# A change to a kernel

A Trainium2 kernel in raw Bass. Each change is traced through the code before it is run; then its result is given, and at the end why.

## The inputs

The reference program's inputs, by name, type and shape:

~~~text
x: float32 [16, 112, 256]
ctx_1024: float32 [16, 375, 256]
L0_xattn_Wq: float32 [256, 256]
L0_xattn_bq: float32 [256]
L0_xattn_Wk: float32 [256, 256]
L0_xattn_bk: float32 [256]
L0_xattn_Wv: float32 [256, 256]
L0_xattn_bv: float32 [256]
L0_xattn_Wo: float32 [256, 256]
L0_xattn_bo: float32 [256]
L0_ffn_classifier_weight: float32 [40, 256]
L0_ffn_e_score_correction_bias: float32 [40]
L0_ffn_gate_up_proj: float32 [40, 256, 256]
L0_ffn_down_proj: float32 [32, 256, 128]
L1_xattn_Wq: float32 [256, 256]
L1_xattn_bq: float32 [256]
L1_xattn_Wk: float32 [256, 256]
L1_xattn_bk: float32 [256]
L1_xattn_Wv: float32 [256, 256]
L1_xattn_bv: float32 [256]
L1_xattn_Wp: float32 [256, 256]
L1_xattn_bp: float32 [256]
L1_ffn_w_gate: float32 [704, 256]
L1_ffn_w_up: float32 [704, 256]
L1_ffn_w_down: float32 [256, 704]
~~~

## The kernel

This version passes the check below. Parts that the changes do not touch are left out, as marked.

~~~python
import numpy as np
import concourse.bass as bass
from concourse import mybir
from contextlib import ExitStack
F32 = mybir.dt.float32
F16 = mybir.dt.float16
U32 = mybir.dt.uint32
ALU = mybir.AluOpType
ACT = mybir.ActivationFunctionType
AX_X = mybir.AxisListType.X
B, S, D = 16, 112, 256
M = 375
KC = 125
NJ = M // KC
H, HD = 16, 16
C2 = D // 128
PAIRS = H // 2
GT, GI = 4, 4
ER, EZ, TOPK, EI = 32, 8, 6, 128
ET = ER + EZ
ESCALE = 2.5
CH = 4
CB = B // CH
CT = CB * S
FI = 704
FCH = [128] * 5 + [64]
EPS = 1e-5
PRED = 1.0 - 2.0 ** -22
MAGIC = 1.5 * 2.0 ** 22
class Chain:
    def __init__(self, eng, sem):
        self.eng, self.sem, self.base, self.i, self.per, self.k = eng, sem, 0, None, 0, 0
    def enter(self, i, per):
        self.i, self.per, self.k = i, per, 0
    def leave(self, trips):
        assert self.k == self.per, f"{self.k} links in a pass, not {self.per}"
        self.base += trips * self.per
        self.i, self.k = None, 0
    def link(self, ins):
        ins.then_inc(self.sem, 1)
        self.k += 1
        if self.i is None:
            self.base += 1
            self.k = 0
            self.eng.wait_ge(self.sem, self.base)
        else:
            self.eng.wait_ge(self.sem, self.i * self.per + (self.base + self.k))
def build(nc, x, ctxT, attn, wc, ebias, wgu, wdn, fg, fu, fd, out):
    ctx = ExitStack()
    with ctx:
        def sb(name, shape, dt=F32):
            return ctx.enter_context(nc.sbuf_tensor(name, shape, dt))
        def sem(name):
            return ctx.enter_context(nc.semaphore(name))
        kscr = nc.dram_tensor("kscr", (B, 2, D, M), F16, kind="Internal").ap()
        qscr = nc.dram_tensor("qscr", (B, 2, D, S), F16, kind="Internal").ap()
        X = sb("X", [S, B * D])
# ... lines 58 to 79 left out
        Vx = [sb(f"Vx{p}", [128, NJ, H, 32]) for p in (0, 1)]
        Pr = [sb(f"Pr{p}", [128, NJ, H, S]) for p in (0, 1)]
        ext = sb("ext", [128, H])
        mm16 = sb("mm16", [128, 2 * H], F16)
# ... lines 84 to 87 left out
        On = sb("On", [128, C2, S])
        xT2 = sb("xT2", [128, C2, B * S])
        wc_sb = sb("wc_sb", [128, C2, ET])
        eb_sb = sb("eb_sb", [128, ET])
        W = sb("W", [128, B * ET])
        rt = sb("rt", [128, 8, ET])
        r8 = sb("r8", [128, 8])
        rs = sb("rs", [128, 4])
        wgu_sb = [sb(f"wgu{p}", [128, C2, 2 * EI]) for p in (0, 1)]
        wdn_sb = [sb(f"wdn{p}", [128, D]) for p in (0, 1)]
        gs = [sb(f"gs{p}", [128, CT]) for p in (0, 1)]
        hE = [sb(f"hE{p}", [128, CT]) for p in (0, 1)]
        wraw = sb("wraw", [128, 6 * D])
        fgT = sb("fgT", [128, C2, FI])
        fuT = sb("fuT", [128, C2, FI])
        fdT = sb("fdT", [128, 6, D])
        sg = sb("sg", [128, FI])
        hf = sb("hf", [128, FI])
        qh = sb("qh", [128, FI])
        xq = sb("xq", [128, D])
        xqT = sb("xqT", [128, C2, S])
        hT = sb("hT", [128, 6, S])
        rc6 = sb("rc6", [128, 96])
        amax = sb("amax", [128, 96])
        sc6 = sb("sc6", [128, 96])
        spare = Pr[0][:, :, :, :].rearrange("r j h q -> r (j h q)")
        qr, qc, wqu = (spare[:, 6 * D * n:6 * D * (n + 1)] for n in range(3))
        ps = ctx.enter_context(nc.psum_tensor("ps", [128, 8, 512], F32))
        s_w = sem("s_w")
        s_id = sem("s_id")
        s_ms = sem("s_ms")
        s_dch = sem("s_dch")
        s_mv = sem("s_mv")
# ... lines 121 to 130 left out
        s_vm, s_ve = sem("s_vm"), sem("s_ve")
        s_st, s_ex = sem("s_st"), sem("s_ex")
        s_av, s_on, s_ym, s_y = sem("s_av"), sem("s_on"), sem("s_ym"), sem("s_y")
        s_oe, s_to, s_oq, s_tn = sem("s_oe"), sem("s_to"), sem("s_oq"), sem("s_tn")
        s_rxn, s_rt, s_rxT, s_lg, s_lx, s_re = (sem(n) for n in ("s_rxn", "s_rt", "s_rxT", "s_lg", "s_lx", "s_re"))
        s_rT2, s_xe = sem("s_rT2"), sem("s_xe")
        s_ew = [sem(f"s_ew{p}") for p in (0, 1)]
        s_gu, s_si, s_he, s_yd, s_ya = (sem(n) for n in ("s_gu", "s_si", "s_he", "s_yd", "s_ya"))
        s_fw = sem("s_fw")
        s_fq, s_ft, s_fe = sem("s_fq"), sem("s_ft"), sem("s_fe")
        s_zm = sem("s_zm")
        s_zx, s_zt, s_zT = sem("s_zx"), sem("s_zt"), sem("s_zT")
        s_zg, s_zs, s_zh, s_zht, s_zhT, s_zd, s_zy = (sem(n) for n in (
            "s_zg", "s_zs", "s_zh", "s_zht", "s_zhT", "s_zd", "s_zy"))
        s_out = sem("s_out")
        block = ctx.enter_context(nc.Block())
        NW = 16 * (2 * 7 + 1 + 2)
        def kslot(s):
            return (0, 0, 1)[s]
        def qslot(s):
            return (0, 1, 0)[s]
        @block.sync
        def _(sp):
            for par in (0, 1):
                sp.sem_inc(s_kst[par], 16)
            sp.dma_start(X[:, :].rearrange("q (b d) -> q b d", b=B), x.rearrange("b q d -> q b d")).then_inc(s_w, 16)
            for l in (0, 1):
                a = attn[l]
                for dst, src in ((wq[l], a["wq"]), (wk[l], a["wk"]), (wv[l], a["wv"]), (wo[l], a["wo"])):
                    sp.dma_start(dst[:, :, :], src.rearrange("(c p) o -> p c o", p=128)).then_inc(s_w, 16)
                sp.dma_start(bqk[l][:, :], a["bqk"]).then_inc(s_w, 16)
                sp.dma_start(bv_sb[l][:, :], a["bv"]).then_inc(s_w, 16)
                sp.dma_start(bo_sb[l][:, :], a["bo"]).then_inc(s_w, 16)
            sp.dma_start(wc_sb[:, :, :], wc.rearrange("(c p) o -> p c o", p=128)).then_inc(s_w, 16)
            sp.dma_start(eb_sb[:, :], ebias.partition_broadcast(128)).then_inc(s_w, 16)
            for l in (0, 1):
                def load_ctx(b, par):
                    sp.dma_start(ctx_sb[par][:, :, :],
                                 ctxT[bass.ds(b, 1)].rearrange("b (c p) m -> p (b c) m", p=128)).then_inc(s_ctx[par], 16)
                def store_split(b, n, par):
                    for s_part in (s_kh, s_kl, s_qh, s_ql):
                        sp.wait_ge(s_part, n)
                    sp.dma_start(kscr[bass.ds(b, 1)].rearrange("b s (c p) m -> p (b s c) m", p=128),
                                 ksp[par][:, :, :, :].rearrange("p s c m -> p (s c) m")).then_inc(s_kst[par], 16)
                    sp.dma_start(qscr[bass.ds(b, 1)].rearrange("b s (c p) m -> p (b s c) m", p=128),
                                 qsp[par][:, :, :, :].rearrange("p s c m -> p (s c) m")).then_inc(s_kst[par], 16)
                if l == 1:
                    sp.wait_ge(s_moe, 1)
                for par in (0, 1):
                    load_ctx(par, par)
                with sp.Fori(0, B // 2 - 1) as i:
                    for par in (0, 1):
                        n = i * 2 + (B * l + par + 2)
# ... lines 184 to 190 left out
                def load_kq(b, par):
                    sp.dma_start(ctx_sb[par][:, :, :],
                                 ctxT[bass.ds(b, 1)].rearrange("b (c p) m -> p (b c) m", p=128)).then_inc(s_vc[par], 16)
                    for s in range(3):
                        kd = kscr[bass.ds(b, 1), kslot(s)].rearrange("b (p r) m -> r (b p) m", r=32)
                        sp.dma_start(Kp[par][32 * s:32 * s + 32, :, :], kd).then_inc(s_kq[par], 16)
                        for a in (0, 1):
                            qd = qscr[bass.ds(b, 1), qslot(s)].rearrange("b (p a r) m -> a r (b p) m", a=2, r=HD)[a]
                            r0 = 32 * s + HD * a
                            sp.dma_start(Qz[par][r0:r0 + HD, :, a, :], qd).then_inc(s_kq[par], 16)
                sp.wait_ge(s_mv, 7)
                def flatten(g, par):
                    sp.wait_ge(s_mT, g + 1)
                    for part in (0, 1):
                        sp.dma_start(Qz[par][96 + part:97 + part, :, :, :].rearrange("o p a q -> o (p a) q"),
                                     mT[H * part:H * part + H, :]).then_inc(s_fl, 16)
                load_kq(0, 0)
                load_kq(1, 1)
                flatten(B * l, 0)
                with sp.Fori(0, B // 2 - 1) as i:
                    for par in (0, 1):
                        flatten(i * 2 + (B * l + par + 1), 1 - par)
                        sp.wait_ge(s_av, i * 2 + (B * l + par + 3))
                        load_kq(i * 2 + (par + 2), par)
                flatten(B * l + B - 1, 1)
                if l == 0:
                    with sp.Fori(0, ER // 2) as i:
                        for par in (0, 1):
                            sp.wait_ge(s_yd, i * (2 * CH) + (CH * (par + 1)))
                            e = i * 2 + par
                            sp.dma_start(wgu_sb[par][:, :, :], wgu[bass.ds(e, 1)].rearrange(
                                "e (c p) o -> p (e c) o", p=128)).then_inc(s_ew[par], 16)
                            sp.dma_start(wdn_sb[par][:, :], wdn[bass.ds(e, 1)].rearrange(
                                "e p o -> p (e o)")).then_inc(s_ew[par], 16)
            for n, w in enumerate((fg, fu)):
                if n >= 1:
                    sp.wait_ge(s_fq, n)
                sp.dma_start(wraw[:, 0:5 * D].rearrange("p (t d) -> p t d", d=D),
                             w[0:640, :].rearrange("(t p) d -> p t d", p=128)).then_inc(s_fw, 16)
                sp.dma_start(wraw[0:64, 5 * D:6 * D], w[640:704, :]).then_inc(s_fw, 16)
            sp.wait_ge(s_fq, 2)
            sp.dma_start(wraw[:, 0:2 * FI].rearrange("p (t d) -> p t d", d=FI),
                         fd.rearrange("(t p) d -> p t d", p=128)).then_inc(s_fw, 16)
            with sp.Fori(0, B) as i:
                sp.wait_ge(s_zy, i + 1)
                sp.dma_start(out[bass.ds(i, 1)].rearrange("b q d -> q (b d)"), X[:, bass.ds(i * D, D)]).then_inc(s_out, 16)
            sp.wait_ge(s_out, 16 * B)
        @block.gpsimd
        def _(pool):
            nc.gpsimd.memset(ones[:, :], 1.0).then_inc(s_ms, 1)
            nc.gpsimd.memset(ident[:, :], 0.0).then_inc(s_id, 1)
            nc.gpsimd.memset(ident16[:, :], 0.0).then_inc(s_id, 1)
            pool.wait_ge(s_id, 2)
            for m in (ident, ident16):
                nc.gpsimd.affine_select(out=m[:, :], in_=m[:, :], compare_op=ALU.not_equal, fill=1.0, base=0,
                                        pattern=[[-1, 128]], channel_multiplier=1).then_inc(s_id, 1)
        @block.tensor
        def _(pe):
            mm = nc.tensor.matmul
            pe.wait_ge(s_w, NW)
            pe.wait_ge(s_id, 4)
            pe.wait_ge(s_ms, 1)
            pe.wait_ge(s_mv, 7)
            pe.sem_inc(s_km, 1)
            for start in (s_tx, s_kh, s_kl, s_qh, s_ql, s_oq, s_y, s_rT2):
                pe.sem_inc(start, 1)
            pe.sem_inc(s_av, 2)
            pe.sem_inc(s_mx, 2)
            pe.sem_inc(s_ex, 2)
            for l in (0, 1):
                g0 = B * l
                if l == 1:
                    pe.wait_ge(s_moe, 1)
                with pe.Fori(0, B // 2) as i:
                    for par in (0, 1):
                        n = i * 2 + (g0 + par + 1)
# ... lines 267 to 288 left out
                def score_rows(g, par, h):
                    pe.wait_ge(s_mx, g * H + (h + 1))
                    last = mm(ps[0:S, h % 2, 0:M], Qz[par][0:96, h // 2, h % 2, :], Kp[par][0:96, h // 2, :],
                              start=True, stop=True)
                    last.then_inc(s_sq, 1)
                def score_cols(g, par, t, j):
                    k = NJ * t + j
                    pe.wait_ge(s_ex, g * (NJ * GT) + (k + 1))
                    for u in (0, 1):
                        p = 2 * t + u
                        last = mm(ps[0:KC, 2 + k % 2, u * 2 * S:(u + 1) * 2 * S], Kp[par][0:98, p, j * KC:(j + 1) * KC],
                                  Qz[par][0:98, p, :, :].rearrange("r a q -> r (a q)"), start=True, stop=True)
                    last.then_inc(s_st, 1)
                def sum_values(g, par, t):
                    pe.wait_ge(s_ex, g * (NJ * GT) + (NJ * (t + 1) + 2))
                    if t == 0:
                        pe.wait_ge(s_ve, g * 2 + 2)
                        pe.wait_ge(s_oq, g + 1)
                    for j in range(NJ):
                        for q in range(GI):
                            h = GI * t + q
                            last = mm(ps[32 * q:32 * q + 32, 4, t * S:(t + 1) * S], Vx[par][0:KC, j, h, :],
                                      Pr[par][0:KC, j, h, :], start=(j == 0), stop=(j == NJ - 1))
                    if t == GT - 1:
                        last.then_inc(s_av, 1)
                def turn_sums(g):
                    pe.wait_ge(s_oe, g + 1)
                    for t in range(GT):
                        last = nc.tensor.transpose(ps[0:S, 4, 128 * t:128 * t + 128], Ot[:, t, :], ident[:, :])
                    last.then_inc(s_to, 1)
                def turn_values(g):
                    pe.wait_ge(s_oq, g + 2)
                    pe.wait_ge(s_y, g + 1)
                    for c in range(C2):
                        last = nc.tensor.transpose(ps[:, 7, D + S * c:D + S * (c + 1)], Oq[0:S, 128 * c:128 * c + 128],
                                                   ident[0:S, 0:S])
                    last.then_inc(s_tn, 1)
                def turn_maxima(g):
                    pe.wait_ge(s_mm, g + 1)
                    nc.tensor.transpose(ps[0:2 * H, 6, 256:256 + S // 2].bitcast(F16), mm16[0:S, :],
                                        ident16[0:S, 0:S]).then_inc(s_mt, 1)
                def project_values(g, par, n2):
                    pe.wait_ge(s_vc[par], n2)
                    pe.wait_ge(s_mT, g + 1)
                    for j in range(NJ):
                        for c in range(C2):
                            last = mm(ps[0:KC, 5 + j // 2, (j % 2) * D:(j % 2 + 1) * D],
                                      ctx_sb[par][:, c, j * KC:(j + 1) * KC], wv[l][:, c, :],
                                      start=(c == 0), stop=(c == C2 - 1))
                    last.then_inc(s_vm, 1)
                def project_out(g):
                    pe.wait_ge(s_on, g + 1)
                    mm(ps[0:S, 7, 0:D], ones[0:1, 0:S], bo_sb[l][0:1, :], start=True, stop=False)
                    for c in range(C2):
                        last = mm(ps[0:S, 7, 0:D], On[:, c, :], wo[l][:, c, :], start=False, stop=(c == C2 - 1))
                    last.then_inc(s_ym, 1)
# ... lines 345 to 373 left out
                with pe.Fori(0, B // 2 - 1) as i:
                    batch(i * 2 + (g0 + 1), 1, True, True, i * 16 + 16 * (half + 2))
                    batch(i * 2 + (g0 + 2), 0, True, True, i * 16 + 16 * (half + 2))
                batch(g0 + B - 1, 1, True, False, None)
                turn_values(g0 + B - 1)
                project_out(g0 + B - 1)
                if l == 0:
                    with pe.Fori(0, B // 2) as i:
                        for par in (0, 1):
                            n = i * 2 + (par + 1)
# ... lines 384 to 388 left out
                            last.then_inc(s_rt, 1)
                            pe.wait_ge(s_rxT, n)
                            for c in range(C2):
                                last = mm(ps[0:S, 2 + par, 0:ET], xT[par][:, c, :], wc_sb[:, c, :],
                                          start=(c == 0), stop=(c == C2 - 1))
                            last.then_inc(s_lg, 1)
                    pe.wait_ge(s_re, B)
                    pe.wait_ge(s_rT2, B + 1)
                    pe.sem_inc(s_yd, 2 * CH)
                    pe.sem_inc(s_he, 2)
                    def up(n, par, c):
                        k = c % 2
                        for half_, bank in ((0, 0), (1, 2)):
                            for q in range(C2):
                                last = mm(ps[:, bank + k, 0:CT], wgu_sb[par][:, q, EI * half_:EI * half_ + EI],
                                          xT2[:, q, c * CT:(c + 1) * CT], start=(q == 0), stop=(q == C2 - 1))
                        last.then_inc(s_gu, 1)
                    def down(n, par, c):
                        k = c % 2
                        pe.wait_ge(s_he, n + 3)
                        pe.wait_ge(s_ya, n + 1)
                        for v in range(CB):
                            last = mm(ps[0:S, 4 + 2 * k + v // 2, (v % 2) * D:(v % 2 + 1) * D],
                                      hE[k][:, v * S:(v + 1) * S], wdn_sb[par][:, :], start=True, stop=True)
                        last.then_inc(s_yd, 1)
                    with pe.Fori(0, ER // 2) as i:
                        for par in (0, 1):
                            pe.wait_ge(s_ew[par], i * 32 + 32)
                            for c in range(CH):
                                n = i * (2 * CH) + (par * CH + c)
                                pe.wait_ge(s_he, n + 1)
                                up(n, par, c)
                                if c >= 1:
                                    down(i * (2 * CH) + (par * CH + c - 1), par, c - 1)
                            down(i * (2 * CH) + (par * CH + CH - 1), par, CH - 1)
            k = 0
            for w, dst in ((0, fgT), (1, fuT), (2, fdT)):
                pe.wait_ge(s_fq, w + 1)
                for a in range(6 if w < 2 else 2):
                    for c in range(C2 if w < 2 else 6):
                        if k >= 2:
# ... lines 430 to 451 left out
            def ffn_down(i):
                pe.wait_ge(s_zh, i + 1)
                for c in range(6):
                    last = nc.tensor.transpose(ps[0:FCH[c], 5 + c // 3, (c % 3) * S:(c % 3 + 1) * S],
                                               qh[0:S, 128 * c:128 * c + FCH[c]], ident[0:S, 0:S])
                last.then_inc(s_zht, 1)
                pe.wait_ge(s_zhT, i * 3 + 3)
                for c in range(6):
                    last = mm(ps[0:S, 7, 0:D], hT[0:FCH[c], c, :], fdT[0:FCH[c], c, :], start=(c == 0), stop=(c == 5))
                last.then_inc(s_zd, 1)
# ... lines 462 to 467 left out
        def _(act):
            A = nc.scalar.activation
            for l in (0, 1):
                g0 = B * l
                if l == 0:
                    act.wait_ge(s_w, NW)
                else:
                    act.wait_ge(s_moe, 1)
                with act.Fori(0, B // 2) as i:
                    for par in (0, 1):
                        n = i * 2 + (g0 + par + 1)
                        act.wait_ge(s_tx, n + 1)
                        A(xT[par][:, :, :].rearrange("p c q -> p (c q)"), ps[:, 6 + par, 0:C2 * S], ACT.Copy).then_inc(s_xT, 1)
                        act.wait_ge(s_km, n + 1)
                        act.wait_ge(s_kst[par], i * 32 + (32 * (B // 2 * l) + 16))
                        for m in range(C2):
                            last = A(ksp[par][:, 0, m, :], ps[:, 2 * par + m, 0:M], ACT.Identity, bias=bqk[l][:, 2 + m:3 + m])
                        last.then_inc(s_kh, 1)
                        act.wait_ge(s_qm, n)
                        for m in range(C2):
                            last = A(qsp[par][:, 0, m, :], ps[:, 4 + par, m * S:(m + 1) * S], ACT.Identity,
# ... lines 489 to 491 left out
                def exps(g, par, t):
                    for j in range(NJ):
                        k = NJ * t + j
                        act.wait_ge(s_st, g * (NJ * GT) + (k + 1))
                        A(Pr[par][0:KC, j, GI * t:GI * t + GI, :].rearrange("r h q -> r (h q)"),
                          ps[0:KC, 2 + k % 2, 0:GI * S], ACT.Exp, scale=scale).then_inc(s_ex, 1)
                def values_out(g, par):
                    act.wait_ge(s_vm, g + 1)
                    A(Vx[par][0:KC, 0:2, :, 0:HD],
                      ps[0:KC, 5, :].rearrange("r (j h d) -> r j h d", j=2, d=HD), ACT.Copy).then_inc(s_ve, 1)
                    A(Vx[par][0:KC, 2, :, 0:HD], ps[0:KC, 6, 0:D].rearrange("r (h d) -> r h d", d=HD),
                      ACT.Copy).then_inc(s_ve, 1)
                def values_turned(g):
                    act.wait_ge(s_tn, g + 1)
                    for c in range(C2):
                        last = A(On[:, c, :], ps[:, 7, D + S * c:D + S * (c + 1)], ACT.Identity, bias=bv_sb[l][:, c:c + 1])
                    last.then_inc(s_on, 1)
                def batch(g, par, prev, more):
                    act.wait_ge(s_av, g + 1)
                    for t in range(GT):
                        exps(g, par, t)
                        if prev and t == 0:
                            values_turned(g - 1)
                    act.wait_ge(s_av, g + 3)
                    A(Ot[:, :, :].rearrange("r t q -> r (t q)"), ps[:, 4, 0:GT * S], ACT.Copy).then_inc(s_oe, 1)
                    if more:
                        values_out(g + 1, 1 - par)
                values_out(g0, 0)
                batch(g0, 0, False, True)
                with act.Fori(0, B // 2 - 1) as i:
                    batch(i * 2 + (g0 + 1), 1, True, True)
                    batch(i * 2 + (g0 + 2), 0, True, True)
                batch(g0 + B - 1, 1, True, False)
                values_turned(g0 + B - 1)
                if l == 0:
                    with act.Fori(0, B // 2) as i:
                        for par in (0, 1):
                            n = i * 2 + (par + 1)
                            act.wait_ge(s_rt, n)
                            A(xT[par][:, :, :].rearrange("p c q -> p (c q)"), ps[:, par, 0:C2 * S], ACT.Copy).then_inc(s_rxT, 1)
                            for c in range(C2):
                                last = A(xT2[:, c, bass.ds((i * 2 + par) * S, S)], ps[:, par, c * S:(c + 1) * S], ACT.Copy)
                            last.then_inc(s_rT2, 1)
                            act.wait_ge(s_lx, n)
                            A(rt[0:S, 1, :], rt[0:S, 0, :], ACT.Exp).then_inc(s_xe, 1)
                    with act.Fori(0, ER // 2) as i:
                        for c2 in range(2 * CH):
                            n = i * (2 * CH) + c2
                            k = c2 % 2
                            act.wait_ge(s_gu, n + 1)
                            act.wait_ge(s_he, n + 1)
                            A(gs[k][:, :], ps[:, k, 0:CT], ACT.Silu).then_inc(s_si, 1)
            k = 0
            for w, dst in ((0, fgT), (1, fuT), (2, fdT)):
                for a in range(6 if w < 2 else 2):
                    for c in range(C2 if w < 2 else 6):
                        act.wait_ge(s_ft, k + 1)
                        if w < 2:
                            o, r, n = dst[:, c, 128 * a:128 * a + FCH[a]], 128, FCH[a]
# ... lines 551 to 554 left out
            def gate(i):
                act.wait_ge(s_zt, i + 1)
                A(xqT[:, :, :].rearrange("p c q -> p (c q)"), ps[:, 4, 0:C2 * S], ACT.Copy).then_inc(s_zT, 1)
                act.wait_ge(s_zg, i + 1)
                A(sg[0:S, :].rearrange("p (a b) -> p a b", a=2), ps[0:S, 0:2, 0:FI // 2], ACT.Silu).then_inc(s_zs, 1)
            def turned(i):
                act.wait_ge(s_zht, i + 1)
                A(hT[:, 0:3, :].rearrange("p c q -> p (c q)"), ps[:, 5, 0:3 * S], ACT.Copy).then_inc(s_zhT, 1)
                A(hT[:, 3:5, :].rearrange("p c q -> p (c q)"), ps[:, 6, 0:2 * S], ACT.Copy).then_inc(s_zhT, 1)
                A(hT[0:64, 5, :], ps[0:64, 6, 2 * S:3 * S], ACT.Copy).then_inc(s_zhT, 1)
# ... lines 565 to 570 left out
        def _(dve):
            V = nc.vector
            ch = Chain(dve, s_dch)
            def hold():
                V.memset(junk[:, :], 0.0)
# ... lines 576 to 593 left out
            def layer_norm(b, dst):
                return V.tensor_scalar(dst[0:S, :], X[:, bass.ds(b * D, D)], mv[0:S, bass.ds(b * 2, 1)],
                                       rstd[0:S, bass.ds(b, 1)], ALU.subtract, ALU.mult)
# ... lines 597 to 616 left out
            dve.wait_ge(s_mv, 7)
            dve.wait_ge(s_w, NW)
            for l in (0, 1):
                g0 = B * l
                norms()
                def split_low(n, par):
                    dve.wait_ge(s_kh, n + 1)
                    for m in range(C2):
                        last = V.scalar_tensor_tensor(ksp[par][:, 1, m, :], ps[:, 2 * par + m, 0:M],
                                                      bqk[l][:, 2 + m:3 + m], ksp[par][:, 0, m, :], ALU.add, ALU.subtract)
                    last.then_inc(s_kl, 1)
                    dve.wait_ge(s_qh, n + 1)
                    for m in range(C2):
                        last = V.scalar_tensor_tensor(qsp[par][:, 1, m, :], ps[:, 4 + par, m * S:(m + 1) * S],
                                                      bqk[l][:, m:m + 1], qsp[par][:, 0, m, :], ALU.add, ALU.subtract)
                    last.then_inc(s_ql, 1)
# ... lines 633 to 644 left out
                def maxima(g, h0, h1):
                    for h in range(h0, h1):
                        dve.wait_ge(s_sq, g * H + (h + 1))
                        V.tensor_reduce(ext[0:S, h:h + 1], ps[0:S, h % 2, 0:M], AX_X, red).then_inc(s_mx, 1)
                def maxima_out(g):
                    dve.wait_ge(s_mx, g * H + (H + 2))
                    ch.link(V.tensor_scalar(mm16[0:S, 0:H], ext[0:S, :], -1.0, None, ALU.mult))
                    V.scalar_tensor_tensor(mm16[0:S, H:2 * H], ext[0:S, :], -1.0, mm16[0:S, 0:H],
                                           ALU.mult, ALU.subtract).then_inc(s_mm, 1)
                    dve.wait_ge(s_mt, g + 1)
                    if not (isinstance(g, int) and g == 0):
                        dve.wait_ge(s_fl, g * 32)
                    V.tensor_copy(mT[0:2 * H, :], ps[0:2 * H, 6, 256:256 + S // 2].bitcast(F16)).then_inc(s_mT, 1)
                def normalise(g):
                    dve.wait_ge(s_to, g + 1)
                    sums = ps[0:S, 4, :].rearrange("q (h e) -> q h e", e=32)
                    ch.link(V.reciprocal(den[0:S, :], sums[:, :, HD]))
                    V.tensor_tensor(Oq[0:S, :].rearrange("q (h d) -> q h d", d=HD), sums[:, :, 0:HD],
                                    den[0:S, :].rearrange("q (h o) -> q h o", o=1).broadcast_to([S, H, HD]),
                                    ALU.mult).then_inc(s_oq, 1)
                def residual(g, b):
                    dve.wait_ge(s_ym, g + 1)
                    xb = X[:, bass.ds(b * D, D)]
                    V.tensor_tensor(xb, xb, ps[0:S, 7, 0:D], ALU.add).then_inc(s_y, 1)
                def batch(g, b, prev, more):
                    if prev:
                        normalise(g - 1)
                    if more:
                        maxima(g + 1, 0, 10)
                    if prev:
                        residual(g - 1, b - 1)
                    if more:
                        maxima(g + 1, 10, H)
                        maxima_out(g + 1)
# ... lines 679 to 690 left out
                if l == 0:
                    norms()
                    with dve.Fori(0, B // 2) as i:
                        ch.enter(i, 2 * 20)
                        for par in (0, 1):
# ... lines 696 to 699 left out
                            ch.link(V.tensor_reduce(rs[0:S, 0:1], ps[0:S, 2 + par, 0:ET], AX_X, ALU.max))
                            V.tensor_scalar(lg, ps[0:S, 2 + par, 0:ET], rs[0:S, 0:1], None, ALU.subtract).then_inc(s_lx, 1)
                            dve.wait_ge(s_xe, n)
                            ch.link(V.tensor_reduce(rs[0:S, 1:2], p_, AX_X, ALU.add))
# ... lines 704 to 709 left out
                            ch.link(V.tensor_scalar(gt, bi, least, None, ALU.is_gt))
                            ch.link(V.tensor_reduce(rs[0:S, 2:3], gt, AX_X, ALU.add))
                            ch.link(V.tensor_scalar(eq, bi, least, None, ALU.is_equal))
                            src, step = eq, 1
                            while step < ET:
                                dst = (cu, c2)[(step.bit_length() - 1) % 2]
                                V.tensor_copy(dst[:, 0:step], src[:, 0:step])
                                ch.link(V.tensor_tensor(dst[:, step:ET], src[:, step:ET], src[:, 0:ET - step], ALU.add))
                                src, step = dst, 2 * step
                            ch.link(V.tensor_scalar(cu, src, rs[0:S, 2:3], float(TOPK), ALU.add, ALU.is_le))
                            ch.link(V.tensor_tensor(eq, eq, cu, ALU.mult))
                            ch.link(V.tensor_tensor(mk, gt, eq, ALU.add))
                            wb = W[0:S, bass.ds((i * 2 + par) * ET, ET)]
                            ch.link(V.scalar_tensor_tensor(wb, p_, ESCALE, mk, ALU.mult, ALU.mult))
                            ch.link(V.tensor_reduce(rs[0:S, 2:3], W[0:S, bass.ds((i * 2 + par) * ET + ER, EZ)], AX_X, ALU.add))
                            xb = X[:, bass.ds((i * 2 + par) * D, D)]
                            V.scalar_tensor_tensor(xb, xn[par][0:S, :], rs[0:S, 2:3], xb, ALU.mult, ALU.add).then_inc(s_re, 1)
                            dve.wait_ge(s_re, n)
                    ch.leave(B // 2)
                    def add_experts(n, e, c):
                        k = c % 2
                        dve.wait_ge(s_yd, n + (1 + 2 * CH))
                        for v in range(CB):
                            b = CB * c + v
                            xb = X[:, b * D:(b + 1) * D]
                            last = V.scalar_tensor_tensor(xb, ps[0:S, 4 + 2 * k + v // 2, (v % 2) * D:(v % 2 + 1) * D],
                                                          W[0:S, bass.ds(e + b * ET, 1)], xb, ALU.mult, ALU.add)
                        last.then_inc(s_ya, 1)
                    dve.sem_inc(s_ya, 2)
                    with dve.Fori(0, ER // 2) as i:
                        for par in (0, 1):
                            for c in range(CH):
                                n = i * (2 * CH) + (par * CH + c)
                                k = c % 2
                                dve.wait_ge(s_si, n + 1)
                                dve.wait_ge(s_yd, n + (2 * CH - 1))
                                V.tensor_tensor(hE[k][:, :], gs[k][:, :], ps[:, 2 + k, 0:CT], ALU.mult).then_inc(s_he, 1)
                                if c >= 1:
                                    add_experts(i * (2 * CH) + (par * CH + c - 1), i * 2 + par, c - 1)
                            add_experts(i * (2 * CH) + (par * CH + CH - 1), i * 2 + par, CH - 1)
                    dve.wait_ge(s_ya, ER * CH + 2)
                    V.memset(rs[:, 3:4], 0.0).then_inc(s_moe, 1)
            for w in range(3):
                dve.wait_ge(s_fw, (32, 64, 80)[w])
                if w >= 1:
                    dve.wait_ge(s_ft, (0, 12, 24)[w])
                quantise(128, wraw, wqu, (96, 96, 88)[w]).then_inc(s_fq, 1)
            dve.wait_ge(s_fe, 36)
            def quantise_x(i):
                ch.link(layer_norm(i, xn[0]))
                if not (isinstance(i, int) and i == 0):
                    dve.wait_ge(s_zt, i)
                quantise(S, xn[0], xq, D // 16).then_inc(s_zx, 1)
            def ffn(i, more):
                dve.wait_ge(s_zs, i + 1)
                hm = V.tensor_tensor(hf[0:S, :].rearrange("p (a b) -> p a b", a=2),
                                     sg[0:S, :].rearrange("p (a b) -> p a b", a=2), ps[0:S, 2:4, 0:FI // 2], ALU.mult)
                hm.then_inc(s_zm, 1)
                dve.wait_ge(s_zm, i + 1)
                quantise(S, hf, qh, FI // 16).then_inc(s_zh, 1)
                if more:
                    quantise_x(i + 2)
                dve.wait_ge(s_zd, i + 1)
                xb = X[:, bass.ds(i * D, D)]
                V.tensor_tensor(xb, xb, ps[0:S, 7, 0:D], ALU.add).then_inc(s_zy, 1)
            norms()
            quantise_x(0)
# ... lines 777 to 783 left out
def kernel(**inputs):
# ... lines 785 to 788 left out
    def give(name, a):
        a = np.ascontiguousarray(a)
        arrays[name] = a
        return nc.dram_tensor(name, a.shape, mybir.dt.from_np(a.dtype), kind="ExternalInput").ap()
    g = {k: np.asarray(v) for k, v in inputs.items()}
    attn = []
    for l, wo in ((0, "o"), (1, "p")):
        p = f"L{l}_xattn_"
        bias = np.stack([g[p + "bq"][:128], g[p + "bq"][128:], g[p + "bk"][:128], g[p + "bk"][128:]], axis=1)
        attn.append({"wq": give(f"wq_{l}", g[p + "Wq"].T), "wk": give(f"wk_{l}", g[p + "Wk"].T),
                     "wv": give(f"wv_{l}", g[p + "Wv"].T), "wo": give(f"wo_{l}", g[p + "W" + wo].T),
                     "bqk": give(f"bqk_{l}", bias), "bv": give(f"bv_{l}", g[p + "bv"].reshape(C2, 128).T),
                     "bo": give(f"bo_{l}", g[p + "b" + wo].reshape(1, D))})
    args = [give("x_in", g["x"]), give("ctxT", g["ctx_1024"].transpose(0, 2, 1)), attn,
            give("wc", g["L0_ffn_classifier_weight"].T), give("ebias", g["L0_ffn_e_score_correction_bias"]),
            give("wgu", g["L0_ffn_gate_up_proj"][:ER].transpose(0, 2, 1)),
            give("wdn", g["L0_ffn_down_proj"].transpose(0, 2, 1)),
            give("fg", g["L1_ffn_w_gate"]), give("fu", g["L1_ffn_w_up"]), give("fd", g["L1_ffn_w_down"])]
    out = nc.dram_tensor("out", (B, S, D), F32, kind="ExternalOutput").ap()
    build(nc, *args, out)
    r = run_bass_kernel_spmd(nc, [arrays], core_ids=[0])
    return r.results[0]["out"]
~~~

## The check

Each version is built for the chip and then run in the instruction-level simulator with its race detector on. The run must end, and the outputs must be finite and agree with the reference within bounds. A version can fail by a data race, a semaphore race, a deadlock, NaN or inf, wrong values, a read of memory that it has not written, or a refusal by the build. The simulator fills memory that was never written with NaN and refuses most reads of bytes that still belong to an earlier tile. The race detector takes semaphore waits and drains, with what follows from them, as order. Queue order serves between TensorE's matmuls and transposes, except in the row-tile case below; on another engine it does not order a compute instruction's write after an earlier compute instruction's read, whatever the distance. It also counts as data races, when nothing orders them, two engines on one PSUM bank and 32-partition quadrant, reads included; two matmuls from different row tiles of one tiling mode into one bank and quadrant; and two Pool instructions in which different Q7 cores both read or both write the same 16 partitions, the cores being counted from each operand's start partition. A wait on an engine's compute instruction covers its earlier compute instructions. Most reads of SBUF or PSUM bytes last written under another tensor's name are refused, padding included.

## Change 1, to the kernel above

~~~diff
--- before.py
+++ after.py
@@ -45,7 +45,15 @@
             self.eng.wait_ge(self.sem, self.base)
         else:
             self.eng.wait_ge(self.sem, self.i * self.per + (self.base + self.k))
-def build(nc, x, ctxT, attn, wc, ebias, wgu, wdn, fg, fu, fd, out):
+class Tally:
+    def __init__(self, eng, name):
+        self.eng, self.reg = eng, eng.alloc_register(name)
+        eng.reg_mov(self.reg, 0)
+    def now(self):
+        return self.eng.snap(self.reg, min_val=0, max_val=ER * CH)
+    def step(self):
+        self.eng.reg_add(self.reg, self.reg, 1)
+def build(nc, x, ctxT, attn, wc, ebias, powers, wgu, wdn, fg, fu, fd, out):
     ctx = ExitStack()
     with ctx:
         def sb(name, shape, dt=F32):
@@ -95,8 +103,12 @@
         rs = sb("rs", [128, 4])
         wgu_sb = [sb(f"wgu{p}", [128, C2, 2 * EI]) for p in (0, 1)]
         wdn_sb = [sb(f"wdn{p}", [128, D]) for p in (0, 1)]
-        gs = [sb(f"gs{p}", [128, CT]) for p in (0, 1)]
-        hE = [sb(f"hE{p}", [128, CT]) for p in (0, 1)]
+        pow_sb = sb("pow_sb", [1, ER // 2])
+        onecol = sb("onecol", [128, 1])
+        used = sb("used", [128, CH * ER])
+        used1 = sb("used1", [1, CH * ER])
+        words = sb("words", [1, 2 * CH])
+        masks = sb("masks", [1, 2 * CH], U32)
         wraw = sb("wraw", [128, 6 * D])
         fgT = sb("fgT", [128, C2, FI])
         fuT = sb("fuT", [128, C2, FI])
@@ -111,6 +123,8 @@
         amax = sb("amax", [128, 96])
         sc6 = sb("sc6", [128, 96])
         spare = Pr[0][:, :, :, :].rearrange("r j h q -> r (j h q)")
+        hE = [[Pr[p][:, :, :, :].rearrange("r j h q -> r (j h q)")[:, c * CT:(c + 1) * CT] for c in range(CH)]
+              for p in (0, 1)]
         qr, qc, wqu = (spare[:, 6 * D * n:6 * D * (n + 1)] for n in range(3))
         ps = ctx.enter_context(nc.psum_tensor("ps", [128, 8, 512], F32))
         s_w = sem("s_w")
@@ -134,7 +148,10 @@
         s_oe, s_to, s_oq, s_tn = sem("s_oe"), sem("s_to"), sem("s_oq"), sem("s_tn")
         s_rxn, s_rt, s_rxT, s_lg, s_lx, s_re = (sem(n) for n in ("s_rxn", "s_rt", "s_rxT", "s_lg", "s_lx", "s_re"))
         s_rT2, s_xe = sem("s_rT2"), sem("s_xe")
-        s_ew = [sem(f"s_ew{p}") for p in (0, 1)]
+        s_gw = [sem(f"s_gw{p}") for p in (0, 1)]
+        s_dw = [sem(f"s_dw{p}") for p in (0, 1)]
+        s_ue, s_de = sem("s_ue"), sem("s_de")
+        s_us, s_uc, s_mk = sem("s_us"), sem("s_uc"), sem("s_mk")
         s_gu, s_si, s_he, s_yd, s_ya = (sem(n) for n in ("s_gu", "s_si", "s_he", "s_yd", "s_ya"))
         s_fw = sem("s_fw")
         s_fq, s_ft, s_fe = sem("s_fq"), sem("s_ft"), sem("s_fe")
@@ -144,7 +161,7 @@
             "s_zg", "s_zs", "s_zh", "s_zht", "s_zhT", "s_zd", "s_zy"))
         s_out = sem("s_out")
         block = ctx.enter_context(nc.Block())
-        NW = 16 * (2 * 7 + 1 + 2)
+        NW = 16 * (2 * 7 + 1 + 3)
         def kslot(s):
             return (0, 0, 1)[s]
         def qslot(s):
@@ -163,6 +180,7 @@
                 sp.dma_start(bo_sb[l][:, :], a["bo"]).then_inc(s_w, 16)
             sp.dma_start(wc_sb[:, :, :], wc.rearrange("(c p) o -> p c o", p=128)).then_inc(s_w, 16)
             sp.dma_start(eb_sb[:, :], ebias.partition_broadcast(128)).then_inc(s_w, 16)
+            sp.dma_start(pow_sb[:, :], powers).then_inc(s_w, 16)
             for l in (0, 1):
                 def load_ctx(b, par):
                     sp.dma_start(ctx_sb[par][:, :, :],
@@ -216,12 +234,13 @@
                 if l == 0:
                     with sp.Fori(0, ER // 2) as i:
                         for par in (0, 1):
-                            sp.wait_ge(s_yd, i * (2 * CH) + (CH * (par + 1)))
                             e = i * 2 + par
+                            sp.wait_ge(s_ue, i * 2 + (par + 1))
                             sp.dma_start(wgu_sb[par][:, :, :], wgu[bass.ds(e, 1)].rearrange(
-                                "e (c p) o -> p (e c) o", p=128)).then_inc(s_ew[par], 16)
+                                "e (c p) o -> p (e c) o", p=128)).then_inc(s_gw[par], 16)
+                            sp.wait_ge(s_de, i * 2 + (par + 1))
                             sp.dma_start(wdn_sb[par][:, :], wdn[bass.ds(e, 1)].rearrange(
-                                "e p o -> p (e o)")).then_inc(s_ew[par], 16)
+                                "e p o -> p (e o)")).then_inc(s_dw[par], 16)
             for n, w in enumerate((fg, fu)):
                 if n >= 1:
                     sp.wait_ge(s_fq, n)
@@ -235,9 +254,14 @@
                 sp.wait_ge(s_zy, i + 1)
                 sp.dma_start(out[bass.ds(i, 1)].rearrange("b q d -> q (b d)"), X[:, bass.ds(i * D, D)]).then_inc(s_out, 16)
             sp.wait_ge(s_out, 16 * B)
+        def load_masks(eng):
+            eng.wait_ge(s_mk, 1)
+            return [[eng.value_load(masks[0:1, 2 * c + p:2 * c + p + 1], min_val=0, max_val=2 ** (ER // 2) - 1)
+                     for p in (0, 1)] for c in range(CH)]
         @block.gpsimd
         def _(pool):
             nc.gpsimd.memset(ones[:, :], 1.0).then_inc(s_ms, 1)
+            nc.gpsimd.memset(onecol[:, :], 1.0).then_inc(s_ms, 1)
             nc.gpsimd.memset(ident[:, :], 0.0).then_inc(s_id, 1)
             nc.gpsimd.memset(ident16[:, :], 0.0).then_inc(s_id, 1)
             pool.wait_ge(s_id, 2)
@@ -249,7 +273,7 @@
             mm = nc.tensor.matmul
             pe.wait_ge(s_w, NW)
             pe.wait_ge(s_id, 4)
-            pe.wait_ge(s_ms, 1)
+            pe.wait_ge(s_ms, 2)
             pe.wait_ge(s_mv, 7)
             pe.sem_inc(s_km, 1)
             for start in (s_tx, s_kh, s_kl, s_qh, s_ql, s_oq, s_y, s_rT2):
@@ -392,35 +416,49 @@
                                 last = mm(ps[0:S, 2 + par, 0:ET], xT[par][:, c, :], wc_sb[:, c, :],
                                           start=(c == 0), stop=(c == C2 - 1))
                             last.then_inc(s_lg, 1)
-                    pe.wait_ge(s_re, B)
+                    pe.wait_ge(s_us, 1)
                     pe.wait_ge(s_rT2, B + 1)
-                    pe.sem_inc(s_yd, 2 * CH)
-                    pe.sem_inc(s_he, 2)
-                    def up(n, par, c):
-                        k = c % 2
-                        for half_, bank in ((0, 0), (1, 2)):
-                            for q in range(C2):
-                                last = mm(ps[:, bank + k, 0:CT], wgu_sb[par][:, q, EI * half_:EI * half_ + EI],
-                                          xT2[:, q, c * CT:(c + 1) * CT], start=(q == 0), stop=(q == C2 - 1))
-                        last.then_inc(s_gu, 1)
-                    def down(n, par, c):
-                        k = c % 2
-                        pe.wait_ge(s_he, n + 3)
-                        pe.wait_ge(s_ya, n + 1)
-                        for v in range(CB):
-                            last = mm(ps[0:S, 4 + 2 * k + v // 2, (v % 2) * D:(v % 2 + 1) * D],
-                                      hE[k][:, v * S:(v + 1) * S], wdn_sb[par][:, :], start=True, stop=True)
-                        last.then_inc(s_yd, 1)
-                    with pe.Fori(0, ER // 2) as i:
-                        for par in (0, 1):
-                            pe.wait_ge(s_ew[par], i * 32 + 32)
-                            for c in range(CH):
-                                n = i * (2 * CH) + (par * CH + c)
+                    mm(ps[0:1, 4, 0:CH * ER], onecol[0:S, :], used[0:S, :], start=True, stop=True).then_inc(s_uc, 1)
+                    for start in (s_ue, s_de, s_he, s_ya):
+                        pe.sem_inc(start, 2)
+                    bits = load_masks(pe)
+                    ups_done, downs_done = Tally(pe, "pe_ups"), Tally(pe, "pe_downs")
+                    def ups(i, par, n16):
+                        pe.wait_ge(s_gw[par], n16)
+                        for c in range(CH):
+                            with pe.If(bits[c][par] >> i & 1):
+                                n = ups_done.now()
                                 pe.wait_ge(s_he, n + 1)
-                                up(n, par, c)
-                                if c >= 1:
-                                    down(i * (2 * CH) + (par * CH + c - 1), par, c - 1)
-                            down(i * (2 * CH) + (par * CH + CH - 1), par, CH - 1)
+                                for half_, bank in ((0, 0), (1, 2)):
+                                    for q in range(C2):
+                                        last = mm(ps[:, bass.ds((n & 1) + bank, 1), 0:CT],
+                                                  wgu_sb[par][:, q, EI * half_:EI * half_ + EI],
+                                                  xT2[:, q, c * CT:(c + 1) * CT], start=(q == 0), stop=(q == C2 - 1))
+                                last.then_inc(s_gu, 1)
+                                ups_done.step()
+                        mm(ps[0:1, 0, CT:CT + 1], onecol[:, :], onecol[:, :], start=True, stop=True).then_inc(s_ue, 1)
+                    def downs(i, par, n16):
+                        pe.wait_ge(s_dw[par], n16)
+                        for c in range(CH):
+                            with pe.If(bits[c][par] >> i & 1):
+                                n = downs_done.now()
+                                pe.wait_ge(s_he, n + 3)
+                                pe.wait_ge(s_ya, n + 1)
+                                for v in range(CB):
+                                    last = mm(ps[0:S, bass.ds((n & 1) * 2 + (4 + v // 2), 1), (v % 2) * D:(v % 2 + 1) * D],
+                                              hE[par][c][:, v * S:(v + 1) * S], wdn_sb[par][:, :], start=True, stop=True)
+                                last.then_inc(s_yd, 1)
+                                downs_done.step()
+                        mm(ps[0:1, 0, CT:CT + 1], onecol[:, :], onecol[:, :], start=True, stop=True).then_inc(s_de, 1)
+                    ups(0, 0, 16)
+                    with pe.Fori(0, ER // 2 - 1) as i:
+                        ups(i, 1, i * 16 + 16)
+                        downs(i, 0, i * 16 + 16)
+                        ups(i + 1, 0, i * 16 + 32)
+                        downs(i, 1, i * 16 + 16)
+                    ups(ER // 2 - 1, 1, 8 * ER)
+                    downs(ER // 2 - 1, 0, 8 * ER)
+                    downs(ER // 2 - 1, 1, 8 * ER)
             k = 0
             for w, dst in ((0, fgT), (1, fuT), (2, fdT)):
                 pe.wait_ge(s_fq, w + 1)
@@ -534,13 +572,17 @@
                             last.then_inc(s_rT2, 1)
                             act.wait_ge(s_lx, n)
                             A(rt[0:S, 1, :], rt[0:S, 0, :], ACT.Exp).then_inc(s_xe, 1)
+                    bits = load_masks(act)
+                    silus_done = Tally(act, "act_silus")
                     with act.Fori(0, ER // 2) as i:
-                        for c2 in range(2 * CH):
-                            n = i * (2 * CH) + c2
-                            k = c2 % 2
-                            act.wait_ge(s_gu, n + 1)
-                            act.wait_ge(s_he, n + 1)
-                            A(gs[k][:, :], ps[:, k, 0:CT], ACT.Silu).then_inc(s_si, 1)
+                        for par in (0, 1):
+                            for c in range(CH):
+                                with act.If(bits[c][par] >> i & 1):
+                                    n = silus_done.now()
+                                    act.wait_ge(s_gu, n + 1)
+                                    A(hE[par][c], ps[:, bass.ds(n & 1, 1), 0:CT].rearrange("p o q -> p (o q)"),
+                                      ACT.Silu).then_inc(s_si, 1)
+                                    silus_done.step()
             k = 0
             for w, dst in ((0, fgT), (1, fuT), (2, fdT)):
                 for a in range(6 if w < 2 else 2):
@@ -726,28 +768,57 @@
                             V.scalar_tensor_tensor(xb, xn[par][0:S, :], rs[0:S, 2:3], xb, ALU.mult, ALU.add).then_inc(s_re, 1)
                             dve.wait_ge(s_re, n)
                     ch.leave(B // 2)
-                    def add_experts(n, e, c):
-                        k = c % 2
-                        dve.wait_ge(s_yd, n + (1 + 2 * CH))
-                        for v in range(CB):
-                            b = CB * c + v
-                            xb = X[:, b * D:(b + 1) * D]
-                            last = V.scalar_tensor_tensor(xb, ps[0:S, 4 + 2 * k + v // 2, (v % 2) * D:(v % 2 + 1) * D],
-                                                          W[0:S, bass.ds(e + b * ET, 1)], xb, ALU.mult, ALU.add)
-                        last.then_inc(s_ya, 1)
-                    dve.sem_inc(s_ya, 2)
-                    with dve.Fori(0, ER // 2) as i:
-                        for par in (0, 1):
-                            for c in range(CH):
-                                n = i * (2 * CH) + (par * CH + c)
-                                k = c % 2
+                    dve.wait_ge(s_re, B)
+                    for c in range(CH):
+                        wc_ = W[0:S, c * CB * ET:(c + 1) * CB * ET].rearrange("q (v e) -> q v e", v=CB)[:, :, 0:ER]
+                        last = V.tensor_reduce(
+                            used[0:S, c * ER:(c + 1) * ER].rearrange("q (p i) -> q p i", p=2),
+                            wc_.rearrange("q v (i p) -> q p i v", p=2), AX_X, ALU.max)
+                    ch.link(last)
+                    V.tensor_scalar(used[0:S, :], used[0:S, :], 0.0, None, ALU.is_gt).then_inc(s_us, 1)
+                    dve.wait_ge(s_uc, 1)
+                    ch.link(V.tensor_scalar(used1[:, :], ps[0:1, 4, 0:CH * ER], 0.0, None, ALU.is_gt))
+                    u3 = used1[:, :].rearrange("o (k i) -> o k i", i=ER // 2)
+                    ch.link(V.tensor_tensor(u3, u3, pow_sb[:, :].rearrange("o (k i) -> o k i", k=1).broadcast_to(
+                        [1, 2 * CH, ER // 2]), ALU.mult))
+                    ch.link(V.tensor_reduce(words[:, :], u3, AX_X, ALU.add))
+                    V.tensor_copy(masks[:, :], words[:, :]).then_inc(s_mk, 1)
+                    bits = load_masks(dve)
+                    gated, added = Tally(dve, "dve_gated"), Tally(dve, "dve_added")
+                    def gate_experts(i, par):
+                        for c in range(CH):
+                            with dve.If(bits[c][par] >> i & 1):
+                                n = gated.now()
                                 dve.wait_ge(s_si, n + 1)
-                                dve.wait_ge(s_yd, n + (2 * CH - 1))
-                                V.tensor_tensor(hE[k][:, :], gs[k][:, :], ps[:, 2 + k, 0:CT], ALU.mult).then_inc(s_he, 1)
-                                if c >= 1:
-                                    add_experts(i * (2 * CH) + (par * CH + c - 1), i * 2 + par, c - 1)
-                            add_experts(i * (2 * CH) + (par * CH + CH - 1), i * 2 + par, CH - 1)
-                    dve.wait_ge(s_ya, ER * CH + 2)
+                                V.tensor_tensor(hE[par][c], hE[par][c],
+                                                ps[:, bass.ds((n & 1) + 2, 1), 0:CT].rearrange("p o q -> p (o q)"),
+                                                ALU.mult).then_inc(s_he, 1)
+                                gated.step()
+                    def add_experts(i, par):
+                        for c in range(CH):
+                            with dve.If(bits[c][par] >> i & 1):
+                                n = added.now()
+                                dve.wait_ge(s_yd, n + 1)
+                                dve.wait_ge(s_ya, n + 2)
+                                for v in range(CB):
+                                    b = CB * c + v
+                                    xb = X[:, b * D:(b + 1) * D]
+                                    y = ps[0:S, bass.ds((n & 1) * 2 + (4 + v // 2), 1), (v % 2) * D:(v % 2 + 1) * D]
+                                    last = V.scalar_tensor_tensor(xb, y.rearrange("q o d -> q (o d)"),
+                                                                  W[0:S, bass.ds(i * 2 + (b * ET + par), 1)], xb,
+                                                                  ALU.mult, ALU.add)
+                                last.then_inc(s_ya, 1)
+                                added.step()
+                    gate_experts(0, 0)
+                    with dve.Fori(0, ER // 2 - 1) as i:
+                        gate_experts(i, 1)
+                        add_experts(i, 0)
+                        gate_experts(i + 1, 0)
+                        add_experts(i, 1)
+                    gate_experts(ER // 2 - 1, 1)
+                    add_experts(ER // 2 - 1, 0)
+                    add_experts(ER // 2 - 1, 1)
+                    dve.wait_ge(s_ya, added.now() + 2)
                     V.memset(rs[:, 3:4], 0.0).then_inc(s_moe, 1)
             for w in range(3):
                 dve.wait_ge(s_fw, (32, 64, 80)[w])
@@ -801,6 +872,7 @@
                      "bo": give(f"bo_{l}", g[p + "b" + wo].reshape(1, D))})
     args = [give("x_in", g["x"]), give("ctxT", g["ctx_1024"].transpose(0, 2, 1)), attn,
             give("wc", g["L0_ffn_classifier_weight"].T), give("ebias", g["L0_ffn_e_score_correction_bias"]),
+            give("powers", 2.0 ** np.arange(ER // 2, dtype=np.float32).reshape(1, -1)),
             give("wgu", g["L0_ffn_gate_up_proj"][:ER].transpose(0, 2, 1)),
             give("wdn", g["L0_ffn_down_proj"].transpose(0, 2, 1)),
             give("fg", g["L1_ffn_w_gate"]), give("fu", g["L1_ffn_w_up"]), give("fd", g["L1_ffn_w_down"])]
~~~

### Trace

1. The hunks, in order.
 - `Tally` is new: one register per count, read with `snap`, stepped with `reg_add`. `build` gains `powers`.
 - The buffers `gs` and `hE` go. `pow_sb`, `onecol`, `used`, `used1`, `words` and `masks` come, and `hE[p][c]` becomes a view of `Pr[p]`.
 - Semaphores: `s_ew` is replaced by `s_gw`, `s_dw`, `s_ue`, `s_de`; `s_us`, `s_uc`, `s_mk` are added. `NW` rises by 16 for one more DMA.
 - SP loads `powers`, and gates the expert weights on `s_ue` and `s_de`.
 - Pool writes `onecol`, and PE waits `s_ms` for 2. `load_masks` reads eight words into registers.
 - PE: a count matmul into bank 4, `ups` into banks 0 to 3, `downs` into banks 4 to 7, each under `If`, and one-element matmuls into bank 0 that raise `s_ue` and `s_de`.
 - ACT: Silu from bank `n & 1` into `hE`, under `If`.
 - DVE: the masks, then `gate_experts` and `add_experts` under `If`.
 - The host passes 16 powers of two.

2. Space and first writes. Removed are 4 × 448 × 4 = 7168 bytes per partition; the new buffers take under 1300. `Pr[p]` has 3·16·112 = 5376 floats per partition and `hE` needs 4·448 = 1792, so the view fits. Silu writes all 128 partitions of each view before the gate or `downs` reads it, under the name `Pr`. `pow_sb` is covered by `NW` = 16·18, which matches 1 + 14 + 3 DMAs. `onecol` is covered by `s_ms` 2.

3. The masks. Index of `used` is c·32 + p·16 + i, from `"q v (i p) -> q p i v"` reduced over v. In `u3`, k = 2c + p, which is the index that `load_masks` uses. The four reductions end in `ch.link(last)`, so the in-place `is_gt` follows them. After `ch.leave`, `self.i` is None and each link waits on its own base. The count matmul waits `s_us`; DVE reads bank 4 after `s_uc`; PE first touches bank 4 again after `s_mk`. The sums are at most 65535, exact in fp32 and converted to uint32. This part closes.

4. Is there a cycle among weights and products? `s_ue` starts at 2; SP waits e + 1 for expert e, so expert 2 waits for 3, which is `ups` of expert 0. `s_de` does the same with `downs`. PE order is ups 0, ups 1, downs 0, ups 2, downs 1, and so on. The load for ups 2 needs ups 0, and SP before it issues the load for downs 1, which needs only the starting 2. In a middle trip, i = 7, `ups(7, 1, 128)` is the eighth load of parity 1; the last is 8·32 = 256, the sixteenth. No cycle appears. Weight overwrites are ordered, because the increment sits on a matmul after all readers and MATMULs complete in program order.

5. Banks of the conditional products. With `s_he` starting at 2, `ups` n waits for n + 1, so gates 0 to n−2 are done. Bank n & 1 and bank 2 + (n & 1) were last read by Silu n−2 and gate n−2, which are therefore complete. `downs` n waits `s_he` n + 3, meaning n + 1 gates, and `s_ya` n + 1, meaning n − 1 additions; its pair of banks was last read by addition n−2. `add_experts` waits `s_ya` n + 2, so the previous addition to X has landed. These close.

6. Is `hE[par][c]` overwritten while `downs` still reads it? Silu for expert 2 waits `s_gu` from `ups(1, 0, ...)`, which PE issues after `downs(0, 0, ...)`. A wait on that matmul covers the earlier ones, so the write is after the reads. Silu's first use of `Pr` follows ACT's own wait for `s_av` at the end of the last batch. The ACT wait on `s_he` that was removed is replaced by this order. DVE's gate waits `s_si`. At the end DVE waits `s_ya` for every addition before `quantise` can reuse `Pr[0]`.

7. The unconditional matmul remains:
 `mm(ps[0:1, 0, CT:CT + 1], onecol[:, :], onecol[:, :], start=True, stop=True).then_inc(s_ue, 1)`.
 It writes bank 0, partition 0, column 448. Its column is outside the 448 that Silu reads, so no byte is shared. The question is who else is in bank 0, quadrant 0, at that point.
 Silu reads `ps[:, bass.ds(n & 1, 1), 0:CT]` over 128 partitions. For even n that is bank 0, all four quadrants.
 First trip, with all four chunks of expert 0 in use: ups n = 0, 1, 2, 3. Before n = 3, PE waits `s_he` for 4, so gates 0 and 1 are done. Silu 2, on bank 0, needs only `s_gu` 3, which ups 2 gives. The one-element matmul then follows ups 3 with no wait between. Nothing PE has waited for says that Silu 2 is finished, and nothing ACT waits for says that this matmul is finished before Silu 2 begins.

8. Does some other wait separate them? ACT waits only `s_gu` n + 1, an increment on an earlier matmul than the one in question. `s_ue` is waited on by SP alone. PE's next `s_he` wait comes after the write. If instead the expert's last used n is even, Silu n itself is released by the matmul directly in front of the one-element write. With an odd last n, Silu n−1 is the open one, as for n = 3. So either parity leaves a bank 0 reader unordered, provided that for an odd last n the preceding product is of the same expert. With 448 tokens and six choices each over 40 experts, used chunks are the ordinary case.
 The Trainium skill, PSUM — Partial Sum Buffer, states that two engines on one bank and quadrant at once collide even at disjoint columns. The check counts that as a data race, so column 448 gives no shelter.

9. The same matmul in `downs`, carrying `s_de`, also goes to bank 0. In trip i = 0, `downs(0, 0, ...)` waits only for gates of expert 0, at most n = 3. Silu of expert 1, n = 4 and 6, may be reading bank 0 then. It is the same fault again. `downs(15, 1)` has waited for every gate it uses, so its write is ordered after the Silus.

10. Remaining places. The bodies under `If` carry their increments and waits on all engines by the same masks, so the counts stay equal. DVE starts no addition before PE has raised `s_ya` by 2. `mm` gets an output with a size-1 bank dimension against a two-dimensional moving operand; the element counts agree, and the Trainium skill does not say that this is refused. The lines left out do not stand between the matmul and Silu.

11. Weighing: the masks, the buffers and the weight order hold. The certain fault in the first expert is PE's one-element write into bank 0, which no wait separates from ACT's Silu read of bank 0. A refusal by the build over the register-held banks or the `If` expressions is the only thing that could come earlier, and nothing printed shows one. The forecast is a PSUM bank conflict reported as a data race.

Verdict before the run: it fails with a data race (chance of passing: 6 in 100).

### Result

The version failed with a data race.

~~~text
PsumBankConflict: PSUM bank conflict (core 0): Activation READ(ps) and the earlier PE WRITE(ps) both use PSUM bank 0, partitions 0-31, and nothing orders them: the earlier instruction is PE instruction #1894 and engine Activation is only synchronized with PE instructions through #1893.
Prior Instruction I-1609 :  PE Matmult out=[dt.float32@ps_set+448:[[4096, 1], [1, 1]]] in=[dt.float32@onecol_set:[[1, 128], [1, 1]], dt.float32@onecol_set:[[1, 128], [1, 1]]] start_tensor_calc=True stop_tensor_calc=True tile_size=(128, 32) tile_position=(0, 0)  update:S[s_ue]++1
Current Instruction I-4198 : ACT Activation out=[dt.float32@Pr0_set:[[5376, 128], [1, 448]]] in=[dt.float32@ps_set:R[Activation_tmp_4196][[4096, 128], [1, 448]], 0, 1, 0] func=ActivationFunctionType.Silu  update:S[s_si]++1
~~~

## Trying a fix

Steps 7 to 9 found it: PE #1894, the `s_ue` matmul at `ps_set+448`, is unordered against Silu's read of bank 0, released through #1893. Both one-element matmuls need a bank whose readers PE has waited for: that of the next product.

~~~diff
--- before.py
+++ after.py
@@ -437,5 +437,8 @@
                                 last.then_inc(s_gu, 1)
                                 ups_done.step()
-                        mm(ps[0:1, 0, CT:CT + 1], onecol[:, :], onecol[:, :], start=True, stop=True).then_inc(s_ue, 1)
+                        nxt = ups_done.now()
+                        pe.wait_ge(s_he, nxt + 1)
+                        mm(ps[0:1, bass.ds(nxt & 1, 1), CT:CT + 1], onecol[:, :], onecol[:, :],
+                           start=True, stop=True).then_inc(s_ue, 1)
                     def downs(i, par, n16):
                         pe.wait_ge(s_dw[par], n16)
@@ -450,5 +453,8 @@
                                 last.then_inc(s_yd, 1)
                                 downs_done.step()
-                        mm(ps[0:1, 0, CT:CT + 1], onecol[:, :], onecol[:, :], start=True, stop=True).then_inc(s_de, 1)
+                        nxt = ups_done.now()
+                        pe.wait_ge(s_he, nxt + 1)
+                        mm(ps[0:1, bass.ds(nxt & 1, 1), CT:CT + 1], onecol[:, :], onecol[:, :],
+                           start=True, stop=True).then_inc(s_de, 1)
                     ups(0, 0, 16)
                     with pe.Fori(0, ER // 2 - 1) as i:
~~~

With N products issued, `s_he` at N + 1 means gates through N − 2, hence Silu N − 2, the last reader of bank N & 1. Silu N waits for a later PE matmul. The waited gates need only products and additions already released by earlier `downs`, so no cycle arises. The risks are register use by two more snaps per pass, and a second fault later in the expert loop; both look small. Chance of passing: 83 in 100.

The patched version passed the check.

The run confirms both edits together, off the chip; no run tested the `downs` hunk alone. They cure the race and keep the conditional experts. "two more snaps per pass" is false: `ups` and `downs` each run twice in a loop pass, so four. The price is an overlap: `ups` now waits for gate N − 2 before the following `downs`. In `downs`, N is unchanged, so its wait adds nothing; only its bank choice matters.

## Why change 1 failed

The deciding rule is in the check and in the PSUM page of the Trainium skill: two engines on one bank and quadrant collide, reads included, even at disjoint columns.

The original kernel had no marker: SP waited `s_yd`, raised by the down products.

On a chip, overlap raises `PSUM_COLLISION` (status 1004) and can corrupt Silu's input; how often the two would overlap is not run.

The trace in hindsight. The forecast was right, by the right cause. Step 7 decided it, and step 8's even case, where Silu n is released by "the matmul directly in front", fits the message better than step 7's n = 3 example.

Step 9 is false in "waits only for gates of expert 0" and in "Silu of expert 1, n = 4 and 6, may be reading bank 0". If n = 6 belongs to expert 1, expert 0 has at least three used chunks, and `downs` 2 also waited `s_ya` 3, meaning 3 − 2 = 1 addition. DVE issues that addition after every gate of expert 1, so Silu 4 and Silu 6 were both finished. The `downs` marker can meet an open Silu only where its expert has at most two used chunks.

The run settles step 11's doubt about the build: register-held banks and the `If` blocks were accepted. The `downs` marker of step 9 was not reported; the patched version moves it to the next product's bank as well.

To carry over. When a dummy matmul is added only to carry a semaphore increment, check its PSUM bank and quadrant against readers and writers on other engines, even at unused columns. A reader released by the preceding matmul is not ordered with the dummy by that release.
